# A change to a kernel

A Trainium2 kernel in raw Bass. Each change is traced through the code before it is run; then its result is given, and at the end why.

## The inputs

From the reference program:

~~~python
kernel_name = 'mk_xattn_seq_d1_seqx_r8_48d724'
~~~

The reference program's inputs, by name, type and shape:

~~~text
x: float32 [8, 256, 128]
ctx_768: float32 [8, 1601, 96]
L0_xattn_wq1: float32 [128, 1024]
L0_xattn_wk1: float32 [128, 1024]
L0_xattn_wv1: float32 [128, 1024]
L0_xattn_wo1: float32 [1024, 128]
L0_xattn_bo1: float32 [128]
L0_xattn_g1: float32 [128]
L0_xattn_b1: float32 [128]
L0_xattn_wq2: float32 [128, 1024]
L0_xattn_wk2: float32 [96, 1024]
L0_xattn_wv2: float32 [96, 1024]
L0_xattn_wo2: float32 [1024, 128]
L0_xattn_bo2: float32 [128]
L0_xattn_g2: float32 [128]
L0_xattn_b2: float32 [128]
L0_xattn_w_ff1: float32 [128, 1024]
L0_xattn_b_ff1: float32 [1024]
L0_xattn_w_ff2: float32 [512, 128]
L0_xattn_b_ff2: float32 [128]
L0_xattn_g3: float32 [128]
L0_xattn_b3: float32 [128]
~~~

## The kernel

This version passes the check below. Parts that the changes do not touch are left out, as marked.

~~~python
from contextlib import ExitStack
import concourse.bass as bass
from concourse import mybir
F32 = mybir.dt.float32
F32R = mybir.dt.float32r
ACT = mybir.ActivationFunctionType
ALU = mybir.AluOpType
AX = mybir.AxisListType
P = 128
AUG = 96
EPS = 1e-5
PAIR = 2
NSB = 3
NPS = 4
LEAD_PE = 3
LEAD_ACT = 2
LEAD_DVE = 1
class Shapes:
    def __init__(self, x, ctx, wq, wff1):
        self.B, self.SQ, self.D = x.shape
        _, self.SK, self.DC = ctx.shape
        self.HD = wq.shape[1]
        self.DH = 64
        self.H = self.HD // self.DH
        self.NP = self.H // PAIR
        self.QT = self.SQ // P
        self.W = PAIR * self.SQ
        self.NSLAB = self.B * self.QT
        self.HC = self.HD // P
        self.FF = wff1.shape[1] // 2
        self.FC = self.FF // P
        self.CT = -(-self.SK // P)
        self.CLAST = self.SK - (self.CT - 1) * P
        assert self.D == P and self.DC == AUG and self.W == 512 and self.SQ == 256
        assert self.NP == 8 and self.B == 8 and self.CLAST > 64 and self.CT % 2
def count(value):
    return max(value, 0) if isinstance(value, int) else value
class Stage:
    def __init__(self, name, nt, krows, last_rows, drows, qrows, ahead, nq, mx_groups, ring):
        self.name = name
        self.nt = nt
        self.krows = krows
        self.lrows = [P] * (nt - 1) + [last_rows]
        self.drows = drows
        self.qrows = qrows
        self.ahead = ahead
        self.nq = nq
        self.mx_groups = mx_groups
        self.ring = ring
    def bank(self, hp, t):
        return self.ring[(hp * self.nt + t) % len(self.ring)]
    def slot(self, hp, t):
        return (hp * self.nt + t) % NPS
    def back(self, hp, t):
        n, i = len(self.ring), hp * self.nt + t
        return next(k for k in range(1, n + 1) if self.ring[(i - k) % n] == self.ring[i % n])
class Pair:
    def __init__(self, b, bs, hp, np_):
        self.b, self.bs, self.hp, self.np_ = b, bs, hp, np_
        self.g = b * np_ + hp
    def next(self, n, last_b):
        if self.hp + n < self.np_:
            return Pair(self.b, self.bs, self.hp + n, self.np_)
        if last_b:
            return None
        return Pair(self.b + 1, self.bs + 1, self.hp + n - self.np_, self.np_)
def build(nc, x, ctx, w, out):
    sh = Shapes(x, ctx, w["wq1"], w["w_ff1"])
    B, SQ, D, H, NP_, QT, W, CT, DC = sh.B, sh.SQ, sh.D, sh.H, sh.NP, sh.QT, sh.W, sh.CT, sh.DC
    NSLAB, HC, FC, HD = sh.NSLAB, sh.HC, sh.FC, sh.HD
    SCALE = float(sh.DH) ** -0.5
    SKP = CT * P
    QROWS = P - DC
    MXW = [402, 400, 400, 400]
    MX0 = [0, 402, 802, 1202]
    assert MX0[-1] + MXW[-1] == sh.SK + sh.SK % 2
    SELF = Stage("self", QT, [P] * QT, P, P, P, 4, 4, 2, [0, 1, 2, 0, 1, 2, 0, 1])
    CROSS = Stage("cross", CT, [P] * CT, sh.CLAST, DC + 1, DC, 2, 4, 16,
                  [t % NSB for t in range(CT)] + [(t + 1) % NSB for t in range(CT)])
    STAGES = (SELF, CROSS)
    with ExitStack() as stack:
        stack.enter_context(nc.allow_non_contiguous_dma(reason="columns of at most 512 values"))
        def sb(name, shape, dt=F32):
            return stack.enter_context(nc.sbuf_tensor(name, shape, dt))
        def sem(name):
            return stack.enter_context(nc.semaphore(name))
        xs = sb("xs", [P, NSLAB, D])
        z = sb("z", [P, 2, 4, D])
        stats = sb("stats", [P, 2, 4, 6])
        mv = sb("mv", [P, 2, 4, 2])
        veps = sb("veps", [P, 2, 4])
        rstd = sb("rstd", [P, 2, 4])
        mhalf = sb("mhalf", [P, 4])
        zeros = sb("zeros", [P, CT, 1])
# ... lines 95 to 111 left out
        zn_hi = sb("zn_hi", [P, 2, QT, P], F32R)
        zn_lo = sb("zn_lo", [P, 2, QT, P], F32R)
        craw = sb("craw", [P, CT, DC])
        ct_hi = sb("ct_hi", [DC + 1, 2, SKP], F32R)
# ... lines 116 to 118 left out
        wq_r = sb("wq_r", [P, H, sh.DH - QROWS], F32R)
        cn_hi = sb("cn_hi", [P, 2, CT, DC + 2], F32R)
        cn_lo = sb("cn_lo", [P, 2, CT, DC + 2], F32R)
        cn_end = sb("cn_end", [P, 2, DC + 2], F32R)
        q_hi = sb("q_hi", [P, 4, W], F32R)
        q_lo = sb("q_lo", [P, 4, W], F32R)
        p_32 = sb("p_32", [P, NPS, W])
        p_hi = sb("p_hi", [P, NPS, W], F32R)
        p_lo = sb("p_lo", [P, NPS, W], F32R)
        mxp = sb("mxp", [P, 4, 4, 4])
        negm = sb("negm", [P, 4, 4], F32R)
        u_sb = sb("u_sb", [P, 2, W])
        rden = sb("rden", [P, 4])
        gelu_probe = sb("gelu_probe", [P, 1])
        o_sum = sb("o_sum", [P, QT, D])
        o_sb = sb("o_sb", [P, PAIR, QT, D])
        w1 = sb("w1", [P, 2, 2 * sh.FF], F32R)
        w1_hi, w1_lo = w1[:, 0], w1[:, 1]
        w2 = sb("w2", [P, FC, D])
        def flat(t):
            return t.rearrange("p a c -> p (a c)")[:, 0:SKP]
        x_old = a_both.rearrange("p a h c -> p a (h c)")[:, :, 0:SKP]
        x_stat = [x_old[:, 0], x_old[:, 1], x_new[:, 0], x_new[:, 1]]
# ... lines 142 to 147 stand in the diff
        banks = [stack.enter_context(nc.psum_tensor(f"bank{i}", [P, 512], F32)) for i in range(8)]
        s_ps = banks[0:3]
        u_ps = banks[3]
        mx_ps = banks[4:6]
        o_ps = banks[6]
        m_ps = banks[7]
        mx_banks = {SELF: mx_ps[0:1], CROSS: mx_ps}
        FIRST_MX = (mx_ps[0], m_ps)
        FIRST_Q = (mx_ps[1], u_ps, o_ps, mx_ps[1])
        q_bank = {SELF: mx_ps[1], CROSS: m_ps}
# ... lines 158 to 160 left out
        gb_in = [sem(f"gb{i}_in") for i in (1, 2, 3)]
        x_in, x0_in, bias_in, consts, ctx_in, stored = (
            sem(n) for n in ("x_in", "x0_in", "bias_in", "consts", "ctx_in", "stored"))
        w_in = [sem(f"w{c}_in") for c in "qkv"]
        wo_in, ff_in, mt_made, mt_step, bias_added = (
            sem(n) for n in ("wo_in", "ff_in", "mt_made", "mt_step", "bias_added"))
        w_ready, w_act, w_dve, a_ready, a_hi_done, a_lo_done, bm_set, ones_set = (
            sem(n) for n in ("w_ready", "w_act", "w_dve", "a_ready", "a_hi_done", "a_lo_done", "bm_set", "ones_set"))
        wt2_ready, wt2_dve, a2_ready, a2_hi_done, a2_lo_done, b_made, b_copied = (
            sem(n) for n in ("wt2_ready", "wt2_dve", "a2_ready", "a2_hi_done", "a2_lo_done", "b_made", "b_copied"))
        wr_ready, wr_done, wk_done, diff_done, d_ready, dhi_done, dlo_done, kap_ready, kap_done, qr_ready, qr_done = (
# ... lines 172 to 177 stand in the diff
        wff_ready, wff_hi, wff_lo = sem("wff_ready"), sem("wff_hi"), sem("wff_lo")
        LN = ("var_ready", "rstd_made", "stat_step", "row_step", "z_made", "zt_ready")
        S = {}
        for st in STAGES:
            S[st.name] = {n: sem(f"{st.name}_{n}") for n in (
                "scores_ready", "exp_done", "plo_done", "pv_done", "q_ready", "qhi_done", "qlo_done",
                "mx_ready", "mx_read", "quarter_ready", "negm_ready", "u_copied", "out_ready", "rden_made",
                "out_read", "half_added", "pair_added", "batch_added", "zhi_done", "zlo_done", "chi_done", "vhi_done",
                "vlo_done", "prow_in", "ctx_ready") + LN}
        for st in STAGES:
            S[st.name]["mrow_in"] = [sem(f"{st.name}_mrow_in{k}") for k in range(st.nq)]
        FFN = {n: sem(f"ff_{n}") for n in LN}
        ff1_ready, gelu_done, act_done, ff2_ready, ff_added = (
            sem(n) for n in ("ff1_ready", "gelu_done", "act_done", "ff2_ready", "ff_added"))
        ffz_hi, ffz_lo = sem("ffz_hi"), sem("ffz_lo")
# ... lines 193 to 205 left out
        def ahead_pairs(st):
            return [Pair(0, 0, n, NP_) for n in range(st.ahead)]
        def tile_ahead(st, pr, t, n, last):
            nxt = pr.next((t + n) // st.nt, last)
            return (nxt, (t + n) % st.nt) if nxt else None
        def first_tiles(st, n):
            return [(Pair(0, 0, i // st.nt, NP_), i % st.nt) for i in range(n)]
        def needs_prep(st, pr, last):
            return not last and pr.hp + st.ahead + 1 == NP_
        def mx_count(st, pr):
            return pr.g * st.mx_groups
# ... lines 217 to 229 left out
        def caught_up(hp, t):
            n = sum(sum(c) for c in CATCH_UP[:hp]) + sum(CATCH_UP[hp][:t])
            out = []
            for i in range(n, n + CATCH_UP[hp][t]):
                pr = C0.next(1 + i // 16, False)
                out.append(("mx", (pr, range(i % 16, i % 16 + 1))))
            return out
        def start(st):
            if st is CROSS:
                return [("q", (C0.next(1, False), prep_ps))]
# ... lines 240 to 243 left out
        def plan(st, pr, last):
            steps = [[] for _ in range(st.nt)]
            nxt = pr.next(st.ahead, last)
            prep = needs_prep(st, pr, last)
            first = isinstance(pr.b, int) and pr.b == 0
            if st is SELF:
                before = pr.next(st.ahead - 1, last)
# ... lines 251 to 266 left out
                if last:
# ... lines 268 to 271 left out
                    for t in range(st.nt):
# ... lines 273 to 276 left out
            n0, n1 = 1, CT
            catching = first and pr.hp < len(CATCH_UP)
            if catching:
                for k in range(CT):
# ... lines 281 to 288 left out
            if first:
                for k in range(CT):
                    if (pr.hp, k) in CROSS_FIRST:
                        steps[k].append(CROSS_FIRST[pr.hp, k])
            after = pr.next(1, last)
            if after:
                for k in range(4):
                    steps[(1 if pr.g == 0 else 4 if pr.hp == NP_ - 1 else 5) + k].append(("kap", (after, k)))
            if pr.g == 0:
                steps[5].append(("qr", (after, m_ps)))
# ... lines 299 to 314 left out
        CGROUPS = [range(0, 4), range(4, 8), range(8, CT_A), range(CT_A, CT)]
        DGROUPS = [range(0, 3), range(3, 7), range(7, CT_A), range(CT_A, CT)]
        DIFFS = ((CT_A, CT), (10, CT_A), (7, 10), (4, 7), (3, 4))
# ... lines 318 to 326 left out
        def m_row(pr):
            return slice(pr.hp % 2 * W, pr.hp % 2 * W + W)
# ... lines 329 to 331 left out
        TWICE = P - sh.CLAST
        LEFT = sh.CLAST - TWICE
        SPLITS = [range(0, 3)] + [range(n, n + 2) for n in range(3, CT, 2)]
# ... lines 335 to 338 left out
        WT_PS = (s_ps[0], s_ps[1], s_ps[2], s_ps[0], u_ps, o_ps)
        A_PS = (m_ps, mx_ps[0], o_ps, mx_ps[1])
        def bank_view(bank, c, rows=P):
# ... lines 342 to 351 left out
        gate_ps = [s_ps[0], mx_ps[0]]
        lin_ps = [s_ps[1], mx_ps[1]]
        ff2_ps = [s_ps[2], u_ps]
# ... lines 355 to 358 left out
        def load_context(sp, b):
            full = (CT - 1) * P
            one = isinstance(b, int)
            src = ctx[b] if one else ctx[bass.ds(b, 1)].rearrange("o s d -> (o s) d")
            sp.dma_start(craw[:, 0:CT - 1, :], src[0:full, :].rearrange("(t p) d -> p t d", p=P)).then_inc(ctx_in, 16)
            sp.dma_start(craw[0:sh.CLAST, CT - 1, :], src[full:sh.SK, :]).then_inc(ctx_in, 16)
            sp.dma_start(craw[sh.CLAST:P, CT - 1, :], src[full:full + TWICE, :]).then_inc(ctx_in, 16)
        def load_end(sp, b, kp):
            sp.wait_ge(S["cross"]["vlo_done"], (b + 1) * len(SPLITS))
            high, low, end = (t.bitcast(F32) for t in (cn_hi[:, kp, CT - 1, :], cn_lo[:, kp, CT - 1, :], cn_end[:, kp, :]))
            sp.dma_start(end[0:sh.CLAST], high[0:sh.CLAST]).then_inc(end_in, 16)
            sp.dma_start(end[sh.CLAST:sh.CLAST + LEFT], low[TWICE:sh.CLAST]).then_inc(end_in, 16)
            sp.dma_start(high[sh.CLAST:P], low[sh.CLAST:P]).then_inc(end_in, 16)
        def mrows(sp, st):
            s = S[st.name]
            def row(pr):
                if st is SELF:
                    sp.wait_ge(s["mx_read"], mx_count(st, pr) + st.mx_groups)
                elif not (isinstance(pr.g, int) and pr.g == 0):
                    sp.wait_ge(s["negm_ready"], pr.g)
                q = pr.hp % st.nq
                for j in range(4):
                    if st is CROSS and isinstance(pr.g, int) and pr.g == 0:
                        sp.wait_ge(s["quarter_ready"], j + 1)
                    if st is SELF:
                        dst = q_hi[AUG:AUG + 1, q, j * P:(j + 1) * P]
                    else:
                        dst = ct_hi[AUG:AUG + 1, pr.bs % 2, m_row(pr)][:, j * P:(j + 1) * P]
                    sp.dma_start(dst.bitcast(F32), negm[:, q, j:j + 1].bitcast(F32)).then_inc(s["mrow_in"][q], 16)
            def kap_rows(pr, n, parts=range(4)):
                sp.wait_ge(kap_done, 4 * pr.g + 2 * n + 2)
                if pr.g > 0:
                    sp.wait_ge(s["scores_ready"], (pr.g - 1) * CT + (7, CT)[n])
# ... lines 392 to 397 stand in the diff
                    sp.wait_ge(s["scores_ready"], (b * NP_ - 1) * CT + DGROUPS[n][-1] + 1)
                src = dk_hi[0:DC, dcols(n)].bitcast(F32).rearrange("p (o c) -> p o c", o=1).to_broadcast([DC, 2, dwidth(n)])
                for dst in parts:
                    sp.dma_start(dst[0:DC, :, dcols(n)].bitcast(F32), src).then_inc(d_in[n], 16)
            def body(pr, last):
                if st is CROSS and pr.hp == 0 and not last:
                    sp.wait_ge(s["vlo_done"], (pr.b + 1) * len(SPLITS))
                    sp.wait_ge(s["ctx_ready"], (pr.b + 1) * 4)
                    if pr.b == 0:
                        sp.wait_ge(d_ready, 4)
                    load_context(sp, pr.b + 1)
                if st is CROSS:
                    after = pr.next(1, last)
                    new = pr.hp == NP_ - 1 and not last
                    if after and pr.g > 0:
                        row(after)
                    if new:
                        load_end(sp, pr.b + 1, (pr.bs + 1) % 2)
                        d_rows(pr.b + 1, 0)
                        d_rows(pr.b + 1, 1)
                    if after:
# ... lines 419 to 424 stand in the diff
                    sp.wait_ge(s["exp_done"], (pr.g + 1) * CT)
                    sp.dma_start(p_lo[sh.CLAST:sh.CLAST + LEFT, k, :].bitcast(F32),
                                 p_hi[TWICE:sh.CLAST, k, :].bitcast(F32)).then_inc(s["prow_in"], 16)
                    if new:
                        d_rows(pr.b + 1, 3)
                    if after:
                        kap_rows(after, 1)
                    return
                nxt = pr.next(st.ahead, last)
# ... lines 434 to 442 left out
                if last and pr.hp == NP_ - 1 - st.ahead:
# ... lines 444 to 461 left out
        def _(sp):
# ... lines 463 to 465 left out
            sp.dma_start(xs[:, QT:], x[1:B].rearrange("b (t p) d -> p (b t) d", p=P)).then_inc(x_in, 16)
# ... lines 467 to 477 left out
        def split_context(pool, b, kp, n):
            s, tiles = S["cross"], slice(SPLITS[n][0], SPLITS[n][-1] + 1)
# ... lines 480 to 482 left out
            nc.gpsimd.tensor_tensor(out=cn_hi[:, kp, tiles, 0:DC], in0=craw[:, tiles, :],
                                    in1=zeros[:, tiles, 0:1].to_broadcast([P, len(SPLITS[n]), DC]),
# ... lines 485 to 488 left out
        def difference_context(pool):
            pool.wait_ge(S["cross"]["ctx_ready"], 4)
            pool.wait_ge(S["cross"]["vlo_done"], len(SPLITS))
            for n, (t0, t1) in enumerate(((10, CT), (7, 10), (4, 7), (3, 4))):
# ... lines 493 to 503 left out
        def high_difference(pool, b, n):
            pool.wait_ge(c32_diff, len(DIFFS) * b)
            t0, t1 = DGROUPS[n][0], DGROUPS[n][-1] + 1
            high, src = (t.rearrange("p (t c) -> p t c", c=P) for t in (dk_hi[0:DC, dcols(n)], ct32_tiles(t0, t1)))
            nc.gpsimd.tensor_tensor(out=high, in0=src, in1=zeros[0:DC, t0:t1, 0:1].to_broadcast([DC, t1 - t0, P]),
# ... lines 509 to 515 left out
        def _(pool):
# ... lines 517 to 521 left out
            def add_pairs(st):
                s = S[st.name]
                def body(pr, last):
# ... lines 525 to 528 left out
                    if st is CROSS and not last and 1 <= pr.hp <= 5:
                        pool.wait_ge(s["pv_done"], pr.b * (NP_ * CT))
                        for n in (pr.hp - 1,) if pr.hp < 5 else (4, 5):
                            split_context(pool, pr.b + 1, (pr.bs + 1) % 2, n)
# ... lines 533 to 540 left out
                    if not last and pr.hp == 0:
                        power(s, pr.b + 1, (pr.bs + 1) % 2, QT)
                    if last and st is SELF and pr.hp == 0:
                        power(S["cross"], 0, 0, QT)
# ... lines 545 to 548 left out
                    if pr.hp == 0:
# ... lines 550 to 554 left out
                        before = bo[:, n:n + 1, :].to_broadcast([P, QT, D])
# ... lines 556 to 567 left out
            g.affine_select(out=fold[:], in_=ident[:], compare_op=ALU.not_equal, fill=-1.0, base=-AUG,
# ... lines 569 to 573 left out
            g.memset(bm[AUG:AUG + 1, :, D:D + 1], 1.0).then_inc(bm_set, 1)
# ... lines 575 to 577 left out
            g.memset(ones0[AUG:AUG + 1].bitcast(F32), 1.0).then_inc(ones_set, 1)
# ... lines 579 to 582 left out
            power(S["self"], 0, 0, QT)
# ... lines 584 to 586 left out
            g.memset(bm[AUG:AUG + 1, :, 0:D], 0.0).then_inc(bm_set, 1)
            pool.wait_ge(bm_set, 3)
            add_pairs(CROSS)
            for c in range(4):
# ... lines 591 to 594 left out
                g.tensor_tensor(out=v, in0=v, in1=bo[:, 2:3, :].to_broadcast([P, 4, D]),
                                op=ALU.add).then_inc(bias_added, 1)
        @block.scalar
        def _(act):
            def copy(dst, src):
                return nc.scalar.activation(dst, src, ACT.Copy)
            def context_group(n, b, kp, bank):
                s = S["cross"]
                act.wait_ge(s["ctx_ready"], b * 4 + n + 1)
                cols = slice(CGROUPS[n][0] * P, CGROUPS[n][0] * P + width(n))
                copy(ct_hi[0:DC, kp, cols], bank[0:DC, 0:width(n)]).then_inc(s["chi_done"], 1)
            def wt_copy(i):
                if by_act(i):
                    m, k = i // 2, i % 2
                    act.wait_ge(w_ready, i + 1)
                    copy(wt[:, m, 4 * k:4 * k + 4, :], bank_view(WT_PS[i], P)).then_inc(w_act, 1)
            def a_high(i):
                act.wait_ge(a_ready, i + 1)
                copy(a_heads(a_hi, i, P), bank_view(A_PS[i], P)).then_inc(a_hi_done, 1)
            def d_high(n, b, bank):
                if b == 0 and n == 0:
# ... lines 616 to 621 stand in the diff
            def query_rest(pr, bank):
                act.wait_ge(qr_ready, pr.g + 1)
                for hh in range(PAIR):
                    i = copy(q_lo[DC:P, pr.hp % CROSS.nq, hh * SQ:hh * SQ + SQ], bank[QROWS * hh:QROWS * hh + QROWS, 0:SQ])
                i.then_inc(qr_done, 1)
            def b_copy(n):
                if n >= 4:
                    act.wait_ge(b_made, n + 1)
                    act.wait_ge(bm_set, 3)
                    copy(b_heads(n), bank_view(b_bank(n), D, DC)).then_inc(b_copied, 1)
            def scale_out(s, g):
                act.wait_ge(s["rden_made"], g + 1)
                act.wait_ge(s["pair_added"], count(g))
                for hh, bank in enumerate((o_ps, m_ps)):
                    for j in range(QT):
                        i = nc.scalar.activation(o_sb[:, hh, j, :], bank[:, j * (D + 2):j * (D + 2) + D], ACT.Copy,
                                                 scale=rden[:, QT * hh + j:QT * hh + j + 1])
                i.then_inc(s["out_read"], 1)
            def z_parts(st, b, kp, bank):
                s = S[st.name]
                act.wait_ge(s["zt_ready"], b + 1)
                i = copy(zt_hi[:, kp, :], bank[:, 0:SQ])
                if st is SELF:
                    i = copy(zn_hi[:, kp, :, :], z[:, kp, 0:QT, :])
                i.then_inc(s["zhi_done"], 1)
            def queries(st, pr, bank):
                s = S[st.name]
                act.wait_ge(s["q_ready"], pr.g + 1)
                copy(q_hi[:, pr.hp % st.nq, :], bank[:]).then_inc(s["qhi_done"], 1)
            def attention(st):
                s = S[st.name]
                def u_copy(g, k):
                    act.wait_ge(s["pv_done"], (g + 1) * st.nt)
                    act.wait_ge(s["out_ready"], count(g - 1))
                    copy(u_sb[0:st.drows, k, :], u_ps[0:st.drows, :]).then_inc(s["u_copied"], 1)
                def exponentials(pr, t):
                    r, bank, k, kr = pr.g * st.nt + t, st.bank(pr.hp, t), st.slot(pr.hp, t), st.krows[t]
                    act.wait_ge(s["scores_ready"], r + 1)
                    act.wait_ge(s["pv_done"], count(r - NPS + 1))
                    nc.scalar.activation(p_32[0:kr, k, :], s_ps[bank][0:kr, :], ACT.Exp, scale=SCALE)
                    nc.scalar.activation(p_hi[0:kr, k, :], s_ps[bank][0:kr, :], ACT.Exp,
                                         scale=SCALE).then_inc(s["exp_done"], 1)
                def body(pr, last):
                    steps, nxt = plan(st, pr, last)
                    for t in range(st.nt):
                        if t == 0 and not (isinstance(pr.g, int) and pr.g == 0):
                            u_copy(pr.g - 1, (pr.hp - 1) % 2)
# ... lines 669 to 674 stand in the diff
                            if what == "prep":
                                context_group(arg, pr.b + 1, (pr.bs + 1) % 2, o_ps)
                            if what == "q":
                                queries(st, *arg)
                            if what == "wt1":
                                wt_copy(arg)
                            if what == "b":
                                b_copy(arg)
                            if what == "ctx":
# ... lines 684 to 705 left out
                for pr, t in first_tiles(st, LEAD_ACT):
# ... lines 707 to 713 left out
            for i in (1, 2, 3):
                act.dma_start(gcol[:, i - 1:i], w[f"g{i}"].rearrange("(p o) -> p o", o=1)).then_inc(gb_in[i - 1], 16)
                act.dma_start(bcol[:, i - 1:i], w[f"b{i}"].rearrange("(p o) -> p o", o=1)).then_inc(gb_in[i - 1], 16)
                if i == 1:
                    act.dma_start(xs[:, 0:QT], x[0].rearrange("(t p) d -> p t d", p=P)).then_inc(x0_in, 16)
            for i, n in enumerate(("bo1", "bo2", "b_ff2")):
                act.dma_start(bo[:, i, :], w[n].rearrange("(o d) -> o d", o=1).to_broadcast([P, D])).then_inc(bias_in, 16)
# ... lines 721 to 730 left out
            def high(c):
                act.wait_ge(FFN["zt_ready"], c + 1)
                copy(q_hi[:, c, :], t_ps[c][:]).then_inc(ffz_hi, 1)
            act.wait_ge(bias_in, 64)
            for c in range(4):
                if c >= 2:
                    high(c)
                for f in range(FC):
                    if (c, f) == (0, 2):
                        scale_out(S["cross"], B * NP_ - 1)
                    act.wait_ge(ff1_ready, 8 * c + 2 * f + 1)
                    act.wait_ge(act_done, count(FC * c + f - 1))
                    nc.scalar.activation(p_32[:, f % 2, :], gate_ps[f % 2][:], ACT.Gelu,
                                         bias=bff1[:, FC + f:FC + f + 1]).then_inc(gelu_done, 1)
        @block.vector
        def _(dve):
            v = nc.vector
            def d_low(n, b, bank):
# ... lines 749 to 754 stand in the diff
            def wr_copy(i):
                dve.wait_ge(wr_ready, i + 1)
                src = prep_ps[:].rearrange("p (h c) -> p h c", h=8)
                v.tensor_copy(a2_hi[:, 8 * i:8 * i + 8, DC:P], src[:, :, 0:QROWS])
                v.tensor_copy(wq_r[:, 8 * i:8 * i + 8, :], src[:, :, QROWS:sh.DH]).then_inc(wr_done, 1)
            def wk_copy():
                dve.wait_ge(w_in[1], 32)
                v.tensor_copy(wk_r[:], raw[0:DC, 1, :]).then_inc(wk_done, 1)
            def wt_copy(i):
# ... lines 764 to 776 left out
            def a2_parts(i):
                k = A_ORDER[i]
                high, src = heads(a2_hi, k % 2, k // 2, DC), bank_view(prep_ps, DC)
                dve.wait_ge(a2_ready, i + 1)
                v.tensor_copy(high, src).then_inc(a2_hi_done, 1)
                dve.wait_ge(a2_hi_done, i + 1)
                v.tensor_tensor(out=heads(a2_lo, k % 2, k // 2, DC), in0=src, in1=high.bitcast(F32),
# ... lines 784 to 789 left out
            def make_mt(parts):
# ... lines 791 to 794 left out
                for k, i in parts:
                    dve.wait_ge(mt_step, k + 1)
                    col = mt[:, k, AUG:AUG + 1]
# ... lines 798 to 802 left out
            def row_tiles(b):
                return [xs[:, bass.ds(b * QT + i, 1), :].rearrange("p o d -> p (o d)") for i in range(QT)]
# ... lines 805 to 818 left out
            def ln_rows(s, tiles, c, k, part=None):
# ... lines 820 to 826 left out
                if part[-1] == n - 1:
                    dve.wait_ge(s["row_step"], c * n + n)
                    v.memset(z[:, k, 0:n, AUG:AUG + 1], 1.0).then_inc(s["z_made"], 1)
            def z_parts(st, b, kp, bank):
# ... lines 831 to 834 left out
                if st is SELF:
                    i = v.tensor_tensor(out=zn_lo[:, kp, :, :], in0=z[:, kp, 0:QT, :],
                                        in1=zn_hi[:, kp, :, :].bitcast(F32), op=ALU.subtract)
                i.then_inc(s["zlo_done"], 1)
            def denominators(st, g):
                s = S[st.name]
                dve.wait_ge(s["out_ready"], g + 1)
                for hh, bank in enumerate((o_ps, m_ps)):
                    den = bank[:, 0:QT * (D + 2)].rearrange("p (j c) -> p j c", j=QT)[:, :, D:D + 1]
                    i = v.reciprocal(rden[:, QT * hh:QT * hh + QT].rearrange("p (j o) -> p j o", o=1), den)
                i.then_inc(s["rden_made"], 1)
            def add_batch(st, b):
                s = S[st.name]
                dve.wait_ge(s["pair_added"], (b + 1) * NP_)
                rows = xs[:, bass.ds(b * QT, QT), :]
                v.tensor_tensor(out=rows, in0=o_sum[:], in1=rows, op=ALU.add).then_inc(s["batch_added"], 1)
            def next_norm(st, hp, t):
                if st is SELF and (hp, t) == (0, 1):
                    ln_stats(S["cross"], row_tiles(0), 0, 0)
                if st is SELF and (hp, t) == (1, 1):
                    ln_rows(S["cross"], row_tiles(0), 0, 0)
# ... lines 856 to 874 left out
            def queries(st, pr, bank):
                s, k = S[st.name], pr.hp % st.nq
                dve.wait_ge(s["qhi_done"], pr.g + 1)
                v.tensor_tensor(out=q_lo[0:st.qrows, k, :], in0=bank[0:st.qrows, :],
                                in1=q_hi[0:st.qrows, k, :].bitcast(F32), op=ALU.subtract).then_inc(s["qlo_done"], 1)
            def maxima(st, pr, groups, mx=None):
                s, k = S[st.name], pr.hp % st.nq
                mx = mx or mx_banks[st]
                for n in groups:
                    dve.wait_ge(s["mx_ready"], mx_count(st, pr) + n + 1)
                    if n == 0:
                        dve.wait_ge(s["mrow_in"][k], count(pr.g // st.nq * 64))
                    if st is SELF:
                        src = mx[n % len(mx)][:].rearrange("p (j k) -> p j k", j=QT)
                        v.tensor_reduce(negm[:, k, QT * n:QT * n + QT], src, AX.X, ALU.max,
# ... lines 890 to 898 left out
                    elif n == st.mx_groups - 1:
                        dve.wait_ge(s["mx_read"], mx_count(st, pr) + n + 1)
                        v.tensor_reduce(negm[:, k, :], mxp[:, k], AX.X, ALU.max, negate=True).then_inc(s["negm_ready"], 1)
            def attention(st):
                s = S[st.name]
                def low_part(pr, t):
                    k, kr = st.slot(pr.hp, t), st.lrows[t]
                    dve.wait_ge(s["exp_done"], pr.g * st.nt + t + 1)
                    v.tensor_tensor(out=p_lo[0:kr, k, :], in0=p_32[0:kr, k, :], in1=p_hi[0:kr, k, :].bitcast(F32),
                                    op=ALU.subtract).then_inc(s["plo_done"], 1)
                def body(pr, last):
# ... lines 910 to 915 stand in the diff
                            if what == "z":
                                z_parts(st, pr.b + 1, (pr.bs + 1) % 2, z_bank[st])
                            if what == "prep":
                                context_copy(arg, pr.b + 1, o_ps)
                            if what == "d":
                                d_low(arg, 0, prep_ps)
                            if what == "wr":
                                wr_copy(arg)
                            if what == "q":
                                queries(st, *arg)
# ... lines 926 to 953 left out
                        if t == 1 and pr.hp == 1 and not last:
# ... lines 955 to 958 left out
                            ln_stats(s, row_tiles(pr.b + 1), pr.b + 1, (pr.bs + 1) % 2)
                        if st is SELF and t == 1 and pr.hp == 2 and not last:
                            ln_rows(s, row_tiles(pr.b + 1), pr.b + 1, (pr.bs + 1) % 2)
                        if st is CROSS and t == 6 and pr.hp in (2, 3) and not last:
                            part = range(pr.hp - 2, pr.hp - 1)
                            ln_rows(s, row_tiles(pr.b + 1), pr.b + 1, (pr.bs + 1) % 2, part)
# ... lines 965 to 984 left out
            def feed_forward():
                rows3 = chunk_tiles(3)
                def last_sums(part):
                    dve.wait_ge(S["cross"]["batch_added"], B)
# ... lines 989 to 1007 left out
            def gated(c, between=()):
                dve.wait_ge(ff2_ready, count(c - 1))
# ... lines 1010 to 1037 left out
        def _(pe):
            mm = nc.tensor.matmul
            def three(dst, k_hi, k_lo, m_hi, m_lo, first=True, last=True):
                mm(dst, k_hi, m_hi, start=first, stop=False)
                mm(dst, k_hi, m_lo, start=False, stop=False)
                return mm(dst, k_lo, m_hi, start=False, stop=last)
            def context_group(n, b, kp, bank):
                s = S["cross"]
# ... lines 1046 to 1051 left out
                for t in CGROUPS[n]:
                    kr, o = CROSS.krows[t], (t - CGROUPS[n][0]) * P
                    ins = nc.tensor.transpose(bank[0:DC, o:o + kr], craw[0:kr, t, :], ident[0:kr, 0:kr])
# ... lines 1055 to 1063 left out
            def kap_fill(pr, n, bank):
# ... lines 1065 to 1070 left out
                if pr.g > 1 and n == 0:
                    pe.wait_ge(S["cross"]["out_read"], pr.g - 1)
                    if pr.hp == NP_ - 2 and pr.b < B - 1:
                        pe.wait_ge(S["cross"]["zlo_done"], pr.b + 2)
# ... lines 1075 to 1077 left out
            def query_rest(pr, bank):
                if pr.g == 0:
                    pe.wait_ge(S["self"]["out_read"], B * NP_ - 4)
                else:
                    pe.wait_ge(kap_done, 4 * max(pr.g, 2))
                    if pr.g >= 2:
                        pe.wait_ge(S["cross"]["qlo_done"], pr.g + 1)
                h = pr.hp * PAIR
                mm(bank[0:2 * QROWS, 0:SQ], wq_r[:, h:h + PAIR, :], zt_hi[:, pr.bs % 2, :],
# ... lines 1087 to 1127 left out
            def prep_copied(pr):
# ... lines 1129 to 1134 left out
                if what == "ctx":
                    pe.wait_ge(S["cross"]["chi_done"], i + 1)
# ... lines 1137 to 1142 left out
                if what == "cz":
                    pe.wait_ge(S["cross"]["zlo_done"], 1)
# ... lines 1145 to 1192 left out
            def z_transposed(st, b, kp, n_queries, n_out, bank):
# ... lines 1194 to 1198 left out
                for j in range(QT):
                    ins = nc.tensor.transpose(bank[:, j * P:(j + 1) * P], z[:, kp, j, :], ident[:])
                ins.then_inc(s["zt_ready"], 1)
            def outputs(st, g, hp, n_queries):
                s = S[st.name]
                pe.wait_ge(s["u_copied"], g + 1)
                pe.wait_ge(s["out_read"], count(g))
# ... lines 1206 to 1215 left out
                for hh, bank in enumerate((o_ps, m_ps)):
                    h = hp * PAIR + hh
                    for j in range(QT):
                        c = hh * SQ + j * P
                        ins = mm(bank[:, j * (D + 2):(j + 1) * (D + 2)], u_sb[0:st.drows, hp % 2, c:c + P], bm[0:st.drows, h, :],
                                 start=True, stop=True)
                ins.then_inc(s["out_ready"], 1)
            def queries(st, pr, bank, n_back=None):
                s, kp = S[st.name], pr.bs % 2
                if pr.hp < st.ahead:
                    pe.wait_ge(s["zlo_done"], pr.b + 1)
                pe.wait_ge(s["qlo_done"], count(pr.g) if n_back is None else n_back)
                if st is CROSS:
                    pe.wait_ge(s["out_read"], count(pr.g - st.ahead - 1))
# ... lines 1230 to 1233 left out
                for hh in range(PAIR):
                    dst = bank[:, hh * SQ:(hh + 1) * SQ]
                    h = pr.hp * PAIR + hh
                    zh, zl = zt_hi[:, kp, :], zt_lo[:, kp, :]
                    mm(dst, ah_all[:, h, :], zh, start=True, stop=False)
                    mm(dst[0:st.qrows], al_all[:, h, 0:st.qrows], zh, start=False, stop=False)
                    ins = mm(dst, ah_all[:, h, :], zl, start=False, stop=True)
                ins.then_inc(s["q_ready"], 1)
            def maxima(st, pr, groups, mx=None):
                s, kp, k = S[st.name], pr.bs % 2, pr.hp % st.nq
                mx = mx or mx_banks[st]
                for n in groups:
# ... lines 1246 to 1249 left out
                    pe.wait_ge(s["mx_read"], count(mx_count(st, pr) + n + 1 - len(mx)))
                    if st is SELF:
                        for j in range(QT):
                            c = (QT * n + j) * P
                            ins = mm(mx[n % len(mx)][:, j * SQ:(j + 1) * SQ], q_hi[:, k, c:c + P], zt_hi[:, kp, :],
                                     start=True, stop=True)
                    else:
                        c, x0, xw = n // 4 * P, MX0[n % 4], MXW[n % 4]
                        ins = mm(mx[n % len(mx)][:, 0:xw], q_hi[0:DC, k, c:c + P], ct_hi[0:DC, kp, x0:x0 + xw],
                                 start=True, stop=True)
                    ins.then_inc(s["mx_ready"], 1)
            def attention(st):
                s = S[st.name]
                def scores(pr, t):
                    kp, k = pr.bs % 2, pr.hp % st.nq
                    if t == 0:
                        pe.wait_ge(s["mrow_in"][k], (pr.g // st.nq + 1) * 64)
                        pe.wait_ge(s["qlo_done"], pr.g + 1)
                    d = st.back(pr.hp, t)
                    if d <= NSB:
                        pe.wait_ge(s["exp_done"], count(pr.g * st.nt + t - d + 1))
                    dst = s_ps[st.bank(pr.hp, t)]
                    c = slice(t * P, (t + 1) * P)
                    if st is SELF:
                        mm(dst[:], zt_hi[:, kp, c], q_hi[:, k, :], start=True, stop=False)
                        mm(dst[:], zt_hi[:, kp, c], q_lo[:, k, :], start=False, stop=False)
                        mm(dst[:], zt_lo[:, kp, c], q_hi[:, k, :], start=False, stop=True).then_inc(s["scores_ready"], 1)
                        return
                    if t == 0:
                        pe.wait_ge(qr_done, pr.g + 1)
                    if t in (0, 7):
                        pe.wait_ge(kap_in[t // 7], 16 * KAP_DMAS * (pr.g + 1))
                    if pr.hp == 0:
# ... lines 1283 to 1295 stand in the diff
                    dst = u_ps[0:st.drows, :]
                    if t == 0:
                        pe.wait_ge(s["u_copied"], count(pr.g))
                        if st is CROSS and pr.hp == 0:
                            pe.wait_ge(s["vlo_done"], (pr.b + 1) * len(SPLITS))
                    pe.wait_ge(s["exp_done"], pr.g * st.nt + t + 1)
                    if st is CROSS and t == CT - 1:
                        if pr.hp == 0:
                            pe.wait_ge(end_in, 48 * (pr.b + 1))
                        mm(dst, cn_hi[:, kp, t, 0:DC + 1], p_hi[:, k, :], start=False, stop=False)
                        pe.wait_ge(s["plo_done"], (pr.g + 1) * CT)
                        pe.wait_ge(s["prow_in"], 16 * (pr.g + 1))
                        n = sh.CLAST + LEFT
                        mm(dst, cn_end[0:n, kp, 0:DC + 1], p_lo[0:n, k, :], start=False, stop=True).then_inc(s["pv_done"], 1)
                        return
                    if st is SELF:
                        vh, vl = zn_hi[:, kp, t, :], zn_lo[:, kp, t, :]
                    else:
                        vh, vl = cn_hi[0:kr, kp, t, 0:DC + 1], cn_lo[0:kr, kp, t, 0:DC + 1]
                    mm(dst, vh, p_hi[0:kr, k, :], start=t == 0, stop=False)
                    mm(dst, vl, p_hi[0:kr, k, :], start=False, stop=False)
                    pe.wait_ge(s["plo_done"], pr.g * st.nt + t + 1)
                    mm(dst, vh, p_lo[0:kr, k, :], start=False, stop=t == st.nt - 1).then_inc(s["pv_done"], 1)
                def body(pr, last):
                    steps, nxt = plan(st, pr, last)
                    for t in range(st.nt):
                        ahead = tile_ahead(st, pr, t, LEAD_PE, last)
                        if ahead:
                            scores(*ahead)
                        after = []
                        for what, arg in steps[t]:
                            if what == "z":
                                z_transposed(st, pr.b + 1, (pr.bs + 1) % 2, nxt.g + 1, pr.g, z_bank[st])
                            if what == "prep":
                                if arg == 0:
                                    pe.wait_ge(s["out_read"], pr.g)
                                context_group(arg, pr.b + 1, (pr.bs + 1) % 2, o_ps)
# ... lines 1333 to 1351 left out
                            if what == "cmx":
                                if arg[1][0] == 0:
                                    pe.wait_ge(s["mx_read"], B * NP_ * st.mx_groups)
                                    pe.wait_ge(S["cross"]["qlo_done"], 1)
# ... lines 1356 to 1360 left out
                            if what in ("wt", "a", "ctx", "wr", "d", "kap", "cz") and st is SELF:
                                after.append((what, arg))
                            if what == "out" and not (isinstance(pr.g, int) and pr.g == 0):
                                args = (pr.g - 1, (pr.hp - 1) % NP_, nxt.g + 1 if nxt else B * NP_)
                                if st is SELF:
                                    after.append(("out", args))
# ... lines 1367 to 1374 left out
                        for what, arg in after:
# ... lines 1376 to 1397 left out
                else:
                    pe.wait_ge(S["self"]["exp_done"], B * NP_ * QT)
                for what, arg in start(st):
                    if what == "q":
                        if st is CROSS:
                            pe.wait_ge(s["mx_read"], mx_count(st, C0) + st.mx_groups)
# ... lines 1404 to 1418 left out
            def feed_forward():
                pe.wait_ge(S["cross"]["exp_done"], B * NP_ * CT)
# ... lines 1421 to 1433 left out
            def transposed(c):
                pe.wait_ge(FFN["z_made"], c + 1)
                if c < 2:
                    pe.wait_ge(S["cross"]["out_read"], B * NP_ - 1)
                    pe.wait_ge(ffz_lo, c)
                else:
                    pe.wait_ge(S["cross"]["out_read"], B * NP_)
# ... lines 1441 to 1443 left out
            def first(c, part=range(FC)):
                pe.wait_ge(ffz_lo, c + 1)
                for f in part:
                    pe.wait_ge(act_done, count(FC * c + f - 1))
# ... lines 1448 to 1450 left out
            def second(c):
                pe.wait_ge(act_done, FC * (c + 1))
                pe.wait_ge(ff_added, count(c - 1))
# ... lines 1454 to 1484 left out
~~~

## The check

Each version is built for the chip and then run in the instruction-level simulator with its race detector on. The run must end, and the outputs must be finite and agree with the reference within bounds. A version can fail by a data race, a semaphore race, a deadlock, NaN or inf, wrong values, a read of memory that it has not written, or a refusal by the build. The simulator fills memory that was never written with NaN and refuses most reads of bytes that still belong to an earlier tile.

## Change 1, to the kernel above

~~~diff
--- before.py
+++ after.py
@@ -142,6 +142,10 @@
         kap = flat(wt[:, 0:2].rearrange("p a c d -> p a (c d)")).bitcast(F32R)
         dk_hi = flat(raw[:, 1:3]).bitcast(F32R)
         dk_lo = flat(w1[:])
+        mb = [t.rearrange("p a q c -> p (a q c)").bitcast(F32) for t in (zn_hi, zn_lo)]
+        PLAIN = 2
+        SEED_BY = ('dve', 'act', 'dve')
+        SEED_STEP = {0: 9, 1: 10, 2: 11}
         CT_A = 11
         ct32 = wt.rearrange("p a c d -> p (a c d)")[0:DC, SKP:SKP + CT_A * P]
         ct32_end = sb("ct32_end", [DC, (CT - CT_A) * P])
@@ -172,6 +176,8 @@
             sem(n) for n in ("wr_ready", "wr_done", "wk_done", "diff_done", "d_ready", "dhi_done", "dlo_done",
                              "kap_ready", "kap_done", "qr_ready", "qr_done"))
         c32_done, c32_diff = sem("c32_done"), sem("c32_diff")
+        seeded = [sem(f"seeded{t}") for t in range(NSB)]
+        mb_in = [sem(f"mb_in{k}") for k in range(2)]
         kap_in = [sem(f"kap_in{n}") for n in range(2)]
         d_in = [sem(f"d_in{n}") for n in range(4)]
         end_in = sem("end_in")
@@ -392,6 +398,10 @@
                 for i in parts:
                     sp.dma_start(x_stat[i][DC:P, KAP_IN[n]].bitcast(F32),
                                  kap[QROWS * i:QROWS * i + QROWS, KAP_IN[n]].bitcast(F32)).then_inc(kap_in[n], 16)
+            def spread_row(pr):
+                sp.wait_ge(s["mrow_in"][pr.hp % st.nq], (pr.g // st.nq + 1) * 64)
+                src = ct_hi[AUG:AUG + 1, pr.bs % 2, m_row(pr)].bitcast(F32).rearrange("p (o c) -> p o c", o=1).to_broadcast([1, P, W])
+                sp.dma_start(mb[pr.g % 2], src).then_inc(mb_in[pr.g % 2], 16)
             def d_rows(b, n, parts=(x_old, x_new)):
                 sp.wait_ge(dhi_done, 4 * b + n + 1)
                 if b > 0:
@@ -419,6 +429,8 @@
                         kap_rows(after, 0)
                     if after and pr.g == 0:
                         row(after)
+                    if after and after.g >= PLAIN:
+                        spread_row(after)
                     if new:
                         d_rows(pr.b + 1, 2)
                     k = st.slot(pr.hp, CT - 1)
@@ -616,6 +628,9 @@
                     act.wait_ge(wk_done, 1)
                 act.wait_ge(d_ready, b * 4 + n + 1)
                 copy(dk_hi[0:DC, dcols(n)], bank[0:DC, 0:dwidth(n)]).then_inc(dhi_done, 1)
+            def seed_scores(pr, t):
+                act.wait_ge(mb_in[pr.g % 2], 16 * (pr.g // 2))
+                copy(s_ps[CROSS.bank(pr.hp, t)][:], mb[pr.g % 2]).then_inc(seeded[t], 1)
             def kap_copy(pr, n, bank):
                 act.wait_ge(kap_ready, 4 * pr.g + n + 1)
                 copy(kap[:, dcols(n)], bank[:, 0:dwidth(n)]).then_inc(kap_done, 1)
@@ -669,6 +684,11 @@
                         ahead = tile_ahead(st, pr, t, LEAD_ACT, last)
                         if ahead:
                             exponentials(*ahead)
+                        after = pr.next(1, last)
+                        if st is CROSS and after and after.g >= PLAIN:
+                            n = t + LEAD_ACT + NSB - CT
+                            if n >= 0 and n < NSB and SEED_BY[n] == "act":
+                                seed_scores(after, n)
                         for what, arg in steps[t]:
                             if what == "z":
                                 z_parts(st, pr.b + 1, (pr.bs + 1) % 2, z_bank[st])
@@ -749,6 +769,10 @@
                 dve.wait_ge(dhi_done, b * 4 + n + 1)
                 v.tensor_tensor(out=dk_lo[0:DC, dcols(n)], in0=bank[0:DC, 0:dwidth(n)],
                                 in1=dk_hi[0:DC, dcols(n)].bitcast(F32), op=ALU.subtract).then_inc(dlo_done, 1)
+            def seed_scores(pr, t):
+                dve.wait_ge(mb_in[pr.g % 2], 16 * (pr.g // 2))
+                dve.wait_ge(S["cross"]["exp_done"], pr.g * CT + t - NSB + 1)
+                v.tensor_copy(s_ps[CROSS.bank(pr.hp, t)][:], mb[pr.g % 2]).then_inc(seeded[t], 1)
             def context_copy(n, b, bank):
                 dve.wait_ge(S["cross"]["chi_done"], b * 4 + n + 1)
                 v.tensor_copy(ct32_tiles(CGROUPS[n][0], CGROUPS[n][-1] + 1), bank[0:DC, 0:width(n)]).then_inc(c32_done, 1)
@@ -910,6 +934,11 @@
                     steps, nxt = plan(st, pr, last)
                     for t in range(st.nt):
                         ahead = tile_ahead(st, pr, t, LEAD_DVE, last)
+                        after = pr.next(1, last)
+                        if st is CROSS and after and after.g >= PLAIN:
+                            for n in range(NSB):
+                                if t == SEED_STEP[n] and SEED_BY[n] == "dve":
+                                    seed_scores(after, n)
                         if ahead:
                             low_part(*ahead)
                         for what, arg in steps[t]:
@@ -1283,13 +1312,15 @@
                         for n in range(4):
                             if t == DGROUPS[n][0]:
                                 pe.wait_ge(d_in[n], 16 * D_DMAS * (pr.b + 1))
-                    if t < NSB:
+                    if t < NSB and pr.g < PLAIN:
                         mm(dst[:], ones0[:], ct_hi[:, kp, m_row(pr)], start=True, stop=False)
+                    if t < NSB and pr.g >= PLAIN:
+                        pe.wait_ge(seeded[t], pr.g - PLAIN + 1)
                     for part, q in enumerate((q_hi, q_lo)):
                         for hh in range(PAIR):
                             h = slice(hh * SQ, hh * SQ + SQ)
                             ins = mm(dst[:, h], x_stat[2 * hh + part][:, c], q[:, k, h], start=False, stop=(part, hh) == (1, 1),
-                                     skip_group_check=t >= NSB)
+                                     skip_group_check=t >= NSB or pr.g >= PLAIN)
                     ins.then_inc(s["scores_ready"], 1)
                 def values(pr, t):
                     kp, k, kr = pr.bs % 2, st.slot(pr.hp, t), st.krows[t]
~~~

### Trace

1. The diff, hunk by hunk.
- Aliases: `mb` is two fp32 views [128, 512] of `zn_hi` and `zn_lo`. New constants are `PLAIN = 2`, `SEED_BY = ('dve','act','dve')` and `SEED_STEP = {0: 9, 1: 10, 2: 11}`.
- Semaphores: `seeded[0..2]`, `mb_in[0..1]`.
- SP: `spread_row` broadcasts the row `ct_hi[AUG, ..., m_row]` into `mb[g % 2]`. It is called for `after.g >= 2`.
- ACT: `seed_scores` copies `mb` into `s_ps[CROSS.bank(pr.hp, t)]`. It is called after `exponentials(*ahead)` for n = 1.
- DVE: `seed_scores` does the same for n = 0 and 2, with an extra wait on `exp_done`. It is called before `low_part(*ahead)`.
- PE: for g >= 2 and t < 3 the `ones0` matmul is replaced by a wait on `seeded[t]`. The remaining matmuls use `start=False`.

2. Constants. `MX0[-1] + MXW[-1]` = 1602 = SK + SK % 2, so SK is 1601 or 1602. CT is then 13 and CLAST is 65 or 66. The CROSS ring has 26 entries: t % 3 for t in 0..12, then (t+1) % 3 for t in 0..12. `bank(hp, t)` is `ring[(hp*13 + t) % 26]`. NP is 8, so hp parity equals g parity.

3. Bank sequence by hand.
- Even pair, t = 10, 11, 12: banks 1, 2, 0. Odd pair after it, t = 0, 1, 2: banks 1, 2, 0. Every distance is 3.
- Odd pair, t = 8..12: banks 0, 1, 2, 0, 1. Even pair after it, t = 0, 1, 2: banks 0, 1, 2. Their previous users are tiles 11, 12 and 10, at distances 2, 2 and 5.

The old PE code handled this with `d = st.back(pr.hp, t)`. At t = 0 and 1 it waits for the exponential two back. At t = 2 the distance 5 exceeds NSB, but the wait made at t = 1 already covers index 25, later than index 23.

4. Does accumulation onto engine-written data work? The Trainium skill's PSUM page says VectorE and ScalarE writes leave the has_written bits alone, and a matmul without the first flag adds where the bit is set. The `ones0` matmuls of pairs 0 and 1 write `dst[:]`, all 128 partitions and 512 columns of each score bank, and nothing printed in CROSS clears them later. The bits are set, so the seed is added to. The fp32 write into PSUM is a legal 4-byte write. This closes.

5. Is the broadcast source legal? The source is [1, 128, 512] and the destination [128, 512], with 65536 elements each. The passing code already moves a [128, 1] column into a [1, 128] row through `dma_start`, so equal counts with unequal shapes can build. Both sides are fp32 after the bitcast. The free size of `zn_hi` is 2*2*128 = 512. This closes.

6. `mb` counts. Pair 2 waits on `mb_in[0]` >= 16, pair 3 on `mb_in[1]` >= 16, pair 4 on `mb_in[0]` >= 32. Each `spread_row` adds 16 to its parity, so the values agree. Can `mb[0]` be overwritten for pair 4 while seeds of pair 2 read it? SP reaches that call in body g = 3, after body g = 2 waited for `exp_done` >= 39. Those exponentials follow scores of pair 2, which waited for all three `seeded`. That reuse is ordered.

7. The row itself: `spread_row` waits for `mrow_in[hp % 4]` >= (g//4 + 1)*64, the full count of four DMAs for that pair. This is the value PE used. Whether the maxima of pair `after` finish before DVE step 9 lies in `plan` lines left out; no verdict rests on it.

8. DVE seed of pair 2, t = 0. It is called in body g = 1 at step 9. The wait is `pr.g * CT + t - NSB + 1` = 26 + 0 - 3 + 1 = 24, so exponentials 0..23 are finished. Index 23 is pair 1, tile 10, in bank 2. The seed writes `CROSS.bank(2, 0)` = bank 0. Who else uses bank 0? Pair 1, tile 11 (index 24) has `ring[24]` = (11+1) % 3 = 0. Its scores are issued by PE at step 8 with a wait of only `exp_done` >= 22, and its two exponentials are issued by ACT at step 9, after exponential 23. Nothing makes the seed wait for exponential 24, which would need `exp_done` >= 25.

9. Could another DVE wait cover it? Before step 9, DVE has run `low_part` up to tile 9, which needs `exp_done` >= 23. `low_part` for tile 10 comes after the seed in program order. The `mb_in` wait is tied to the `negm` row and SP's earlier waits, none of which reaches exponential 24: the SP wait for `(pr.g + 1) * CT` stands after `spread_row`. In the reverse direction, ACT's exponentials 24 wait on `scores_ready` and `pv_done` only, not on the seed. The seed write and the two ACT reads of bank 0 are therefore unordered, and both become ready around exponential 23.

10. ACT seed, n = t + 2 + 3 - 13 = t - 8, so n = 1 falls at t = 9, after the exponentials of tile 11. For pair 2 the target is bank 1, and pair 1 tile 12 (index 25) also has bank 1. Its exponentials come at ACT step 10, after the seed. PE scores of tile 12 add onto tile 9's contents there after waiting for `exp_done` >= 23, which is met before the seed. `seed_scores` on ACT has no wait on PE, so this is an unordered PE write against an ACT write.

11. DVE seed t = 2 of pair 2 waits for 26 + 2 - 3 + 1 = 26, all of pair 1, and writes bank 2, last used by index 23. Ordered. Pair 3, following an even pair: the t = 0 wait is 37, index 36 is pair 2 tile 10, bank 1, and the seed goes to bank 1. Ordered. For t = 1 ACT has finished tile 11 in bank 2 and seeds bank 2. Only odd-to-even transitions fail, starting with pair 2.

12. Weighing. The seed waits assume distance 3, while the ring gives distance 2 when an even pair follows an odd one. The missing order exists on every schedule, and it touches one PSUM bank from two engines. Corrupted scores would follow, but the unordered access is met first. A stall before DVE step 9 remains possible through the unseen plan, though nothing printed shows it. The forecast is a data race on score bank 0 or 1 at the first seeding.

Verdict before the run: it fails with a data race (chance of passing: 4 in 100).

### Result

The version failed with a data race.

~~~text
PsumBankConflict: PSUM bank conflict (core 0): Activation WRITE(bank1) and the earlier PE WRITE(bank1) both use PSUM bank 1, partitions 0-31, and nothing orders them: the earlier instruction is PE instruction #2099 and engine Activation is only synchronized with PE instructions through #2092.
Prior Instruction I-18917 :  PE Matmult out=[dt.float32@bank1_set+256:[[512, 128], [1, 256]]] in=[dt.float32r@q_lo_set+768:[[2048, 128], [1, 256]], dt.float32r@x_new_set+3200:[[3328, 128], [1, 128]]] start_tensor_calc=False stop_tensor_calc=True tile_size=(128, 128) tile_position=(0, 0)  update:S[cross_scores_ready]++1
Current Instruction I-4600 : ACT Activation wait:S[mb_in0]>=16 out=[dt.float32@bank1_set:[[512, 128], [1, 512]]] in=[dt.float32@zn_hi_set:[[512, 128], [1, 512]], 0, 1, 0] func=ActivationFunctionType.Copy  update:S[seeded1]++1
~~~

## Trying a fix

Step 10 already found this fault. The ACT write is pair 2's seed of bank 1 (`seeded1`, `mb_in0`>=16). PE #2099 is pair 1's last matmul of tile 12, from column 3200 - 1664 = 1536, and ACT has followed PE only through #2092. Step 8's DVE wait needs the same cure: distances taken from `back`.

~~~diff
--- before.py
+++ after.py
@@ -687,7 +687,7 @@
                         after = pr.next(1, last)
                         if st is CROSS and after and after.g >= PLAIN:
-                            n = t + LEAD_ACT + NSB - CT
-                            if n >= 0 and n < NSB and SEED_BY[n] == "act":
-                                seed_scores(after, n)
+                            for n in range(NSB):
+                                if SEED_BY[n] == "act" and t + LEAD_ACT == CT + n - CROSS.back(after.hp, n):
+                                    seed_scores(after, n)
                         for what, arg in steps[t]:
                             if what == "z":
@@ -772,5 +772,5 @@
             def seed_scores(pr, t):
                 dve.wait_ge(mb_in[pr.g % 2], 16 * (pr.g // 2))
-                dve.wait_ge(S["cross"]["exp_done"], pr.g * CT + t - NSB + 1)
+                dve.wait_ge(S["cross"]["exp_done"], pr.g * CT + t - CROSS.back(pr.hp, t) + 1)
                 v.tensor_copy(s_ps[CROSS.bank(pr.hp, t)][:], mb[pr.g % 2]).then_inc(seeded[t], 1)
             def context_copy(n, b, bank):
~~~

For even pairs ACT now seeds bank 1 at step 10, behind tile 12's exponentials, and DVE waits for 25 exponentials before pair 2's bank 0. Odd pairs keep distance 3. Tile 2 of an even pair has distance 5 and still waits for its bank's last reader. PE needs `seeded[1]` only at step 11, so no cycle shows in the printed order. The remaining risk is a left-out `plan` step or the place of `spread_row` at a batch's end, which could stall DVE at step 9. Chance of passing: 80 in 100.

The patched version failed with a data race.

~~~text
RaceCondition: Single-core race (core 0)
WRITE(bank1) without proper synchronization with prior op READ(bank1) which is Activation instruction #766, but this WRITE is only synchronized with Activation instructions through #759.
Prior Instruction I-4602 : ACT Activation out=[dt.float32r@p_hi_set+512:[[2048, 128], [1, 512]]] in=[dt.float32@bank1_set:[[512, 128], [1, 512]], 0, 0.125, 0] func=ActivationFunctionType.Exp  update:S[cross_exp_done]++1
Current Instruction I-4604 : ACT Activation wait:S[mb_in0]>=16 out=[dt.float32@bank1_set:[[512, 128], [1, 512]]] in=[dt.float32@zn_hi_set:[[512, 128], [1, 512]], 0, 1, 0] func=ActivationFunctionType.Copy  update:S[seeded1]++1
~~~

### A second try, on top of the first

The first try's cause held and its PE conflict is gone, but its patch fell short on ACT itself: the seed now meets the last reader of the bank on its own engine. The READ of bank 1 is the `p_hi` exponential of pair 1's tile 12, slot 25 % 4 = 1, which is offset 512. `seed_scores` on ACT writes that bank with only the `mb_in0` wait. ACT is known complete through #759 while the read is #766, so issue order alone does not order the write behind it. The line at fault is the change's `act.wait_ge(mb_in[pr.g % 2], ...)` standing alone. The DVE twin also waits on `exp_done`. ACT needs that same wait: for pair 2, tile 1, 26 + 1 - 2 + 1 = 26, which #766 brings; for pair 3, 39 + 1 - 3 + 1 = 38, tile 11 of pair 2.

~~~diff
--- before.py
+++ after.py
@@ -631,4 +631,5 @@
             def seed_scores(pr, t):
                 act.wait_ge(mb_in[pr.g % 2], 16 * (pr.g // 2))
+                act.wait_ge(S["cross"]["exp_done"], pr.g * CT + t - CROSS.back(pr.hp, t) + 1)
                 copy(s_ps[CROSS.bank(pr.hp, t)][:], mb[pr.g % 2]).then_inc(seeded[t], 1)
             def kap_copy(pr, n, bank):
~~~

The wait names exactly the exponential that last read the bank, and the `p_32` read before it was issued earlier. ACT issued both before the wait, so it cannot stall on itself, and later increments of `exp_done` come after it on the same engine. The DVE seeds already carry this wait. PE reads nothing new. What remains is a fault not yet reached: a left-out `plan` step near a batch's end, or a left-out user of the score banks or of `mb`. Chance of passing: 83 in 100.

The patched version passed the check.

The run confirms the order on the checked schedule; the patched version was not run on a chip. The patch cures the fault: PE still gets its first three tiles seeded for every pair from 2. An even pair's ACT seed now comes one step later, and each ACT seed waits for an exponential to complete. No run tested the DVE hunk alone, so it is not proven by itself.

## Why change 1 failed

ACT or DVE may write a seed into a score bank only when the earlier uses of that bank are complete, both the matmul that filled it and the exponentials that read it. By the Trainium skill's PSUM page, two different engines must be kept apart by bank and quadrant. The second run adds the rule within one engine, here ACT: issue order is not completion, so ACT's own read needs a counted wait or an explicit drain too.

Before the change PE made the first write itself with `ones0`, behind an `exp_done` wait at the distance that `back` gives, or, at tile 2 of an even pair, behind the wait already made at tile 1.

A chip would be harmed. The same page says that two engines on one bank and quadrant at once raise a hardware error. Even without overlap, ACT issues the seed before tile 12's exponentials: it either replaces the tile 9 contents that tile 12 adds onto, or overwrites tile 12's scores.

The trace in hindsight. The forecast was right: step 10 names the pair reported, and step 3 supplies the distance of two behind it.

Step 12 is false in "The seed waits assume distance 3": that holds for the DVE seed. The ACT seed waits only on `mb_in`, and only its place after tile 11's exponentials assumes three.

Step 11 is false in "ACT has finished tile 11 in bank 2" and in "Only odd-to-even transitions fail". ACT has issued tile 11's exponentials there, and no wait shows them complete. The second run reports this lack of a wait on an odd-to-even transition; the same line served the others.

The DVE race of steps 8 and 9 with tile 11's exponentials recounts correctly, but no message shows it. In the patched version that wait is 26 + 0 - 2 + 1 = 25, which covers index 24. Step 7 left the maxima timing to left-out lines; the patched version keeps the DVE seed steps and passes.

To carry over. When an engine write is moved ahead into a rotating PSUM bank, compute the bank's previous user at every wrap of the ring, and check that the writer waits for that user's matmul and for the completion of its readers, those on its own engine included, not for a fixed distance back.
